# Reordering of the vector engine's codebook-slot work around the first LoRA add, and a split of the tensor engine's filler matmuls

A Trainium2 kernel in raw Bass, reviewed for correctness before it was run.

## The reference

~~~python
import numpy as np
import jax
import jax.numpy as jnp
def _softmax(x, axis=-1):
    return jax.nn.softmax(x, axis=axis)
def _gelu(x):
    return jax.nn.gelu(x, approximate=True)
def _silu(x):
    return jax.nn.silu(x)
def _sigmoid(x):
    return jax.nn.sigmoid(x)
def _layernorm(x, axis=-1, eps=1e-05):
    m = jnp.mean(x, axis=axis, keepdims=True)
    v = jnp.var(x, axis=axis, keepdims=True)
    return (x - m) / jnp.sqrt(v + eps)
def _scatter_add(tgt, idx, src, axis=0):
    return tgt.at[idx].add(src)
def _segment_sum(src, seg, n):
    return jax.ops.segment_sum(src, seg, n)
kernel_name = 'mk_cond_resid_d2_seqx_r8_1b612b'
def setup_inputs(seed: int=0):
    np.random.seed(seed)
    _w = jnp.asarray
    def _rec_inputs():
        import jax
        import jax.numpy as jnp
        _rk = jax.random.key(seed)
        x = -0.000125 + 0.9999 * jax.random.normal(jax.random.fold_in(_rk, 1), (64, 32, 512), jnp.float32)
        _lenS = 32 - jax.random.randint(jax.random.fold_in(_rk, 7), (64,), 0, max(1, 32 // 4) + 1, jnp.int32)
        _lenS2 = 32 - jax.random.randint(jax.random.fold_in(_rk, 8), (64,), 0, max(1, 32 // 4) + 1, jnp.int32)
        condB_codebook = -0.0625 + 0.715345 * jax.random.normal(jax.random.fold_in(_rk, 11), (64,), jnp.float32)
        itok_B_0_15 = jax.random.randint(jax.random.fold_in(_rk, 12), (64,), 0, 16, jnp.int32)
        return (x, condB_codebook, itok_B_0_15)
    x, condB_codebook, itok_B_0_15 = _rec_inputs()
    def _L0_cond_setup():
        import jax, jax.numpy as jnp
        import numpy as np
        GROUP = 128
        LORA_ALPHA = 32.0
        LORA_RANK = 64
        key = jax.random.key(seed)
        k1, k2, k3, k4 = jax.random.split(key, 4)
        O, I = (512, 512)
        x = jax.random.normal(k1, (4, 256, I), dtype=jnp.float32)
        weight = jax.random.normal(k2, (O, I), dtype=jnp.float32) * 0.02
        wg = weight.reshape(O, I // GROUP, GROUP)
        scale_log = jnp.log(jnp.clip(jnp.max(jnp.abs(wg), axis=2, keepdims=True), 1e-05))
        codebook = jnp.array([-1.0, -0.25, 0.0, 1.0], dtype=jnp.float32)
        lora_A = jax.random.normal(k3, (LORA_RANK, I), dtype=jnp.float32) * 0.02
        lora_B = jax.random.normal(k4, (O, LORA_RANK), dtype=jnp.float32) * 0.02
        return {'x': x, 'weight': weight, 'scale_log': scale_log, 'codebook': codebook, 'lora_A': lora_A, 'lora_B': lora_B}
    _L0_cond_all = _L0_cond_setup()
    _L0_cond_in = {k: v for k, v in _L0_cond_all.items() if k in ('weight', 'scale_log', 'lora_A', 'lora_B')}
    del _L0_cond_all
    def _L1_cond_setup():
        import jax, jax.numpy as jnp
        import numpy as np
        B, C, T = (64, 32, 512)
        S, D = (16, 32)
        key = jax.random.key(seed)
        k1, k2, k3 = jax.random.split(key, 3)
        x = jax.random.normal(k1, (B, C, T), dtype=jnp.float32)
        condition = jax.random.randint(k2, (B,), 0, S, dtype=jnp.int64)
        bound = float(np.sqrt(6.0 / C))
        weights = jax.random.uniform(k3, (S, C, D), dtype=jnp.float32, minval=-bound, maxval=bound)
        return {'x': x, 'condition': condition, 'weights': weights}
    _L1_cond_all = _L1_cond_setup()
    _L1_cond_in = {k: v for k, v in _L1_cond_all.items() if k in ('weights',)}
    del _L1_cond_all
    return {'x': x, 'condB_codebook': condB_codebook, 'itok_B_0_15': itok_B_0_15, 'L0_cond_weight': _L0_cond_in['weight'], 'L0_cond_scale_log': _L0_cond_in['scale_log'], 'L0_cond_lora_A': _L0_cond_in['lora_A'], 'L0_cond_lora_B': _L0_cond_in['lora_B'], 'L1_cond_weights': _L1_cond_in['weights']}
def reference(x, condB_codebook, itok_B_0_15, L0_cond_weight, L0_cond_scale_log, L0_cond_lora_A, L0_cond_lora_B, L1_cond_weights):
    import jax
    import jax.numpy as jnp
    def _L0_cond_ref(x, weight, scale_log, codebook, lora_A, lora_B):
        import jax, jax.numpy as jnp
        import numpy as np
        GROUP = 128
        LORA_ALPHA = 32.0
        LORA_RANK = 64
        O, I = weight.shape
        lora_delta = lora_B @ lora_A * (LORA_ALPHA / LORA_RANK)
        cb = codebook / jnp.clip(jnp.max(jnp.abs(codebook)), 1e-08)
        scale = jnp.exp(scale_log)
        wg = (weight + lora_delta).reshape(O, I // GROUP, GROUP)
        normalized = wg / scale
        thresholds = (cb[:-1] + cb[1:]) * 0.5
        idx = jnp.searchsorted(thresholds, normalized, side='left')
        quantized = cb[idx]
        w = jax.lax.stop_gradient(quantized - normalized) + normalized
        w_q = (w * scale).reshape(O, I)
        w_eff = w_q + lora_delta
        return x @ w_eff.T
    def _L1_cond_ref(x, condition, weights):
        import jax, jax.numpy as jnp
        import numpy as np
        B, C, T = (64, 32, 512)
        S, D = (16, 32)
        W = weights[condition]
        return jnp.einsum('bct,bcd->bdt', x, W)
    x = x + _L0_cond_ref(x, L0_cond_weight, L0_cond_scale_log, condB_codebook, L0_cond_lora_A, L0_cond_lora_B)
    x = x + _L1_cond_ref(x, itok_B_0_15, L1_cond_weights)
    return x
_drawn_inputs = setup_inputs
def setup_inputs(seed=0):
    import zlib
    import numpy as np
    out = dict(_drawn_inputs(seed))
    spreads = {}
    factors = {}
    for name, (base, spread) in spreads.items():
        noise = np.random.default_rng([zlib.crc32(name.encode()), seed]).standard_normal(out[name].shape)
        drawn = base * np.exp(spread * noise) if base else spread * noise
        out[name] = jnp.asarray(drawn.astype(out[name].dtype))
    for name, factor in factors.items():
        out[name] = (out[name] * factor).astype(out[name].dtype)
    return out
~~~

## The kernel before

This version passed the check below.

~~~python
from contextlib import ExitStack
import concourse.bass as bass
from concourse import mybir
ALU = mybir.AluOpType
ACT = mybir.ActivationFunctionType
F32 = mybir.dt.float32
F32R = mybir.dt.float32r
I32 = mybir.dt.int32
AX_X = mybir.AxisListType.X
P = 128
BIG = 1.5e38
SLOTS = 8
LORA_SCALE = 32.0 / 64.0
LOG2E = 1.4426950408889634
LN2_HI = 0.693359375
LN2_LO = -2.12194440e-4
ROUND = 1.5 * 2.0 ** 23 + 127.0
EXP_COEFFS = [1 / 5040.0, 1 / 720.0, 1 / 120.0, 1 / 24.0, 1 / 6.0, 0.5, 1.0]
def build(nc, x, codebook, tokens, weight, scale_log, lora_a, lora_b, experts, out):
    B, C, T = x.shape
    O, I = weight.shape
    R = lora_a.shape[0]
    L = codebook.shape[0]
    G = scale_log.shape[1]
    NE = experts.shape[0]
    PB = P // C
    RT = B * C // P
    OC = O // P
    IC = I // P
    HALVES = 2
    HO = O // HALVES
    UH = OC // HALVES
    NB_OUT = 3
    STORES = ((4, 4, 4, 4), (4, 4, 4, 2, 1, 1))
    LT = 2
    POOL_SLOTS = (4, 0)
    KEEP_WARM = 20
    WARM_UP = 10
    Z_FIRST = (11,1,1)
    EARLY = sum(Z_FIRST)
    TURN_AT = (12,14)
    assert G == IC and T == I and L == 64
    x_rows = x.rearrange("b c t -> (b c) t").rearrange("(r p) t -> p r t", p=P)
    out_rows = out.rearrange("b c t -> (b c) t").rearrange("(r p) t -> p r t", p=P)
    picked_dram = nc.dram_tensor("picked_dram", (B, C * C), F32, kind="Internal").ap()
    with ExitStack() as ctx:
        def sb(name, shape, dt=F32):
            return ctx.enter_context(nc.sbuf_tensor(name, shape, dt))
        def bank(name, shape):
            return ctx.enter_context(nc.psum_tensor(name, shape, F32))
        def sem(name):
            return ctx.enter_context(nc.semaphore(name))
        x_sb = sb("x_sb", [P, RT, T])
        w_sb = sb("w_sb", [P, OC, I])
        la_sb = sb("la_sb", [R, I])
        lb_sb = sb("lb_sb", [P, OC, R])
        slog = sb("slog", [P, OC, G])
        cb_raw = sb("cb_raw", [P, L])
        tok_sb = sb("tok_sb", [B, 1], I32)
        picked = sb("picked", [B, C * C])
        blocks = sb("blocks", [P, RT, P])
        ident = sb("ident", [P, P])
        cb = sb("cb", [P, L])
        half_cb = sb("half_cb", [P, L])
        cbmax = sb("cbmax", [P, 2])
        tree = sb("tree", [P, L + 1])
        used = sb("used", [P, L])
        unused = sb("unused", [P, L])
        level = sb("level", [P, L])
        held = sb("held", [P, L + 1])
        step = sb("step", [P, L])
        step_up = sb("step_up", [P, L])
        key = sb("key", [P, L])
        junk = sb("junk", [P, 1 + SLOTS, L])
        top = sb("top", [P, SLOTS])
        top_step = sb("top_step", [P, SLOTS])
        base = sb("base", [P, 1])
        count = sb("count", [P, 1])
        count_i = sb("count_i", [P, 1], I32)
        warm_sb = sb("warm_sb", [P, 1])
        NSC = OC * G
        e_x = sb("e_x", [P, NSC])
        e_t = sb("e_t", [P, NSC])
        e_k = sb("e_k", [P, NSC])
        e_r = sb("e_r", [P, NSC])
        e_2k = sb("e_2k", [P, NSC])
        e_p = sb("e_p", [P, 2, NSC])
        scale = sb("scale", [P, OC, G])
        rscale = sb("rscale", [P, OC, G])
        scale_diag = sb("scale_diag", [P, UH, G, P])
        HI = UH * I
        lbt = sb("lbt", [R, O])
        norm = sb("norm", [P, HI])
        jump = sb("jump", [P, 7, HI])
        acc = sb("acc", [P, HI])
        diff = acc
        quant = w_sb
        m_hi = sb("m_hi", [P, IC, O], F32R)
        m_lo = sb("m_lo", [P, IC, O], F32R)
        z_hi = sb("z_hi", [P, RT, IC, P], F32R)
        z_lo = sb("z_lo", [P, RT, IC, P], F32R)
        z_sb = x_sb
        out_sb = x_sb
        delta_ps = bank("delta_ps", [P, UH, I])
        turn_ps = bank("turn_ps", [P, IC, P])
        z_ps = [bank(f"z_ps{i}", [P, IC, P]) for i in range(2)]
        out_ps = bank("out_ps", [P, NB_OUT, 512])
        turn_bank = [turn_ps[:] if u != 1 else out_ps[:, 2].rearrange("p (i n) -> p i n", i=IC) for u in range(OC)]
        early_z = [z_ps[0][:], z_ps[1][:]] + [out_ps[:, k].rearrange("p (i n) -> p i n", i=IC) for k in range(2)]
        def z_bank_no(r):
            return r % (4 if r < EARLY else 2)
        lora_in = sem("lora_in")
        slog_in = sem("slog_in")
        cb_in = sem("cb_in")
        tok_in = sem("tok_in")
        w_in = [sem(f"w_in{u}") for u in range(OC)]
        XD = RT // LT
        x_in = [sem(f"x_in{i}") for i in range(XD)]
        picked_in = sem("picked_in")
        blocks_clear = sem("blocks_clear")
        picked_ready = sem("picked_ready")
        pool_step = sem("pool_step")
        ident_ready = sem("ident_ready")
        blocks_ready = sem("blocks_ready")
        lbt_turned = sem("lbt_turned")
        lbt_ready = sem("lbt_ready")
        delta_ready = sem("delta_ready")
        delta_used = sem("delta_used")
        picked_out = sem("picked_out")
        scale_ready = sem("scale_ready")
        scale_diag_ready = sem("scale_diag_ready")
        jump_ready = sem("jump_ready")
        pool_sum_ready = sem("pool_sum_ready")
        quant_ready = sem("quant_ready")
        warm = sem("warm")
        z_copied = sem("z_copied")
        turned = sem("turned")
        m_hi_ready = sem("m_hi_ready")
        m_lo_ready = sem("m_lo_ready")
        z_ready = sem("z_ready")
        z_hi_ready = sem("z_hi_ready")
        z_lo_ready = sem("z_lo_ready")
        out_ready = sem("out_ready")
        out_copied = sem("out_copied")
        stored = sem("stored")
        dve_step = sem("dve_step")
        search_step = sem("search_step")
        block = ctx.enter_context(nc.Block())
        @block.sync
        def _(sp):
            sp.dma_start(tok_sb[:], tokens.rearrange("(b o) -> b o", o=1)).then_inc(tok_in, 16)
            sp.dma_start(slog[:], scale_log.rearrange("(u p) g one -> p u (g one)", p=P)).then_inc(slog_in, 16)
            sp.dma_start(lb_sb[:], lora_b.rearrange("(u p) r -> p u r", p=P)).then_inc(lora_in, 16)
            sp.dma_start(la_sb[:], lora_a).then_inc(lora_in, 16)
            def load_w(u):
                sp.dma_start(w_sb[:, u], weight[u * P:(u + 1) * P]).then_inc(w_in[u], 16)
            def load_x(i):
                rows = slice(i * LT, (i + 1) * LT)
                sp.dma_start(x_sb[:, rows], x_rows[:, rows]).then_inc(x_in[i], 16)
            load_w(0)
            load_w(1)
            load_x(0)
            sp.wait_ge(picked_ready, 1)
            sp.dma_start(picked_dram, picked[:]).then_inc(picked_out, 16)
            load_x(1)
            sp.wait_ge(picked_out, 16)
            sp.wait_ge(blocks_clear, 1)
            for q in range(PB):
                sp.dma_start(blocks[q * C:(q + 1) * C, :, q * C:(q + 1) * C],
                             picked_dram.rearrange("(r q) (c d) -> q c r d", q=PB, c=C)[q]
                             ).then_inc(blocks_ready, 16)
            for i in range(2, XD):
                load_x(i)
                if i == XD // 2:
                    load_w(2)
                    load_w(3)
            sent = 0
            for h in range(HALVES):
                r = 0
                for k in STORES[h]:
                    sent += 1
                    sp.wait_ge(out_copied, h * RT + r + k)
                    sp.dma_start(out_rows[:, r:r + k, h * HO:(h + 1) * HO],
                                 out_sb[:, r:r + k, h * HO:(h + 1) * HO]).then_inc(stored, 16)
                    r += k
            sp.wait_ge(stored, 16 * sent)
        @block.gpsimd
        def _(pool):
            nc.gpsimd.memset(ident[:], 0.0).then_inc(pool_step, 1)
            pool.wait_ge(pool_step, 1)
            nc.gpsimd.affine_select(out=ident[:], in_=ident[:], compare_op=ALU.not_equal, fill=1.0, base=0,
                                    pattern=[[-1, P]], channel_multiplier=1).then_inc(ident_ready, 1)
            pool.wait_ge(tok_in, 16)
            nc.gpsimd.indirect_dma_start(picked[:], None, experts.rearrange("e c d -> e (c d)"),
                                         bass.IndirectOffsetOnAxis(ap=tok_sb[:, 0:1], axis=0)).then_inc(picked_in, 16)
            nc.gpsimd.memset(blocks[:], 0.0).then_inc(blocks_clear, 1)
            pool.wait_ge(picked_in, 16)
            diagonal = picked[:, 0:C * C:C + 1]
            nc.gpsimd.tensor_scalar(diagonal, diagonal, 1.0, None, ALU.add).then_inc(picked_ready, 1)
            for s in range(1, POOL_SLOTS[0]):
                pool.wait_ge(jump_ready, s + 1)
                if s > 1:
                    pool.wait_ge(pool_sum_ready, s - 1)
                nc.gpsimd.tensor_tensor(jump[:, 0], jump[:, 0], jump[:, s], ALU.add).then_inc(pool_sum_ready, 1)
            for r in range(RT):
                pool.wait_ge(z_copied, r + 1)
                flat = z_hi[:, r].rearrange("p i n -> p (i n)")
                nc.gpsimd.tensor_tensor(z_lo[:, r].rearrange("p i n -> p (i n)"), z_sb[:, r],
                                        flat.bitcast(F32), ALU.subtract).then_inc(z_lo_ready, 1)
        @block.scalar
        def _(act):
            act.dma_start(cb_raw[:], codebook.rearrange("(o l) -> o l", o=1).broadcast_to([P, L])
                          ).then_inc(cb_in, 16)
            act.wait_ge(ident_ready, 1)
            nc.scalar.activation(warm_sb[:], ident[:, 0:1], ACT.Copy).then_inc(warm, 1)
            act.wait_ge(lbt_turned, 1)
            nc.scalar.activation(lbt[:], turn_ps[0:R].rearrange("p a b -> p (a b)"), ACT.Copy,
                                 scale=LORA_SCALE).then_inc(lbt_ready, 1)
            act.wait_ge(scale_ready, 1)
            for u in range(UH):
                for g in range(G):
                    nc.scalar.activation(scale_diag[:, u, g], ident[:], ACT.Copy,
                                         scale=scale[:, u, g:g + 1]).then_inc(scale_diag_ready, 1)
            def high_z(r):
                act.wait_ge(z_ready, r + 1)
                bank = early_z[z_bank_no(r)]
                nc.scalar.activation(z_hi[:, r], bank, ACT.Copy).then_inc(z_hi_ready, 1)
                nc.scalar.activation(z_sb[:, r], bank.rearrange("p i n -> p (i n)"), ACT.Copy
                                     ).then_inc(z_copied, 1)
            def high_m(u):
                act.wait_ge(turned, u + 1)
                nc.scalar.activation(m_hi[:, :, u * P:(u + 1) * P], turn_bank[u], ACT.Copy).then_inc(m_hi_ready, 1)
            def copy_out(n):
                h, r = n // RT, n % RT
                act.wait_ge(out_ready, n + 1)
                nc.scalar.activation(out_sb[:, r, h * HO:(h + 1) * HO], out_ps[:, n % NB_OUT, 0:HO],
                                     ACT.Copy).then_inc(out_copied, 1)
            for u in range(UH):
                for r in range(sum(Z_FIRST[:u]), sum(Z_FIRST[:u + 1])):
                    high_z(r)
                high_m(u)
            for r in range(sum(Z_FIRST[:UH]), EARLY):
                high_z(r)
            for r in range(RT):
                if r + EARLY < RT:
                    high_z(r + EARLY)
                copy_out(r)
                if r == TURN_AT[0]:
                    high_m(2)
                if r == TURN_AT[1]:
                    high_m(3)
            for n in range(RT, 2 * RT):
                copy_out(n)
        @block.tensor
        def _(pe):
            pe.wait_ge(ident_ready, 1)
            for _ in range(WARM_UP):
                nc.tensor.matmul(delta_ps[:, 0, 0:P], ident[:], ident[:], start=True, stop=True)
            pe.wait_ge(lora_in, 32)
            for u in range(OC):
                last = nc.tensor.transpose(turn_ps[0:R, u, :], lb_sb[:, u, :], ident[:])
            last.then_inc(lbt_turned, 1)
            def delta(u):
                if u == 0:
                    pe.wait_ge(lbt_ready, 1)
                if u == UH:
                    pe.wait_ge(delta_used, 1)
                nc.tensor.matmul(delta_ps[:, u % UH], lbt[:, u * P:(u + 1) * P], la_sb[:], start=True,
                                 stop=True).then_inc(delta_ready, 1)
            def make_z(r):
                pe.wait_ge(x_in[r // (RT // XD)], 16)
                if r == 0:
                    pe.wait_ge(blocks_ready, 16 * PB)
                before = [t for t in range(r) if z_bank_no(t) == z_bank_no(r)]
                if before:
                    pe.wait_ge(z_copied, before[-1] + 1)
                for i in range(IC):
                    last = nc.tensor.matmul(early_z[z_bank_no(r)][:, i, :], x_sb[:, r, i * P:(i + 1) * P], blocks[:, r, :],
                                            start=True, stop=True)
                last.then_inc(z_ready, 1)
            def turn(u):
                pe.wait_ge(quant_ready, u + 1)
                if u == 0:
                    pe.wait_ge(scale_diag_ready, UH * G)
                if u >= UH:
                    pe.wait_ge(m_lo_ready, u if u > UH else 1)
                own = slice(u * P, (u + 1) * P)
                for i in range(IC):
                    chunk = slice(i * P, (i + 1) * P)
                    if u >= UH:
                        last = nc.tensor.transpose(turn_bank[u][:, i, :], quant[:, u, chunk], ident[:])
                        continue
                    nc.tensor.matmul(turn_bank[u][:, i, :], quant[:, u, chunk], scale_diag[:, u, i], start=True, stop=False)
                    if i == u:
                        nc.tensor.matmul(turn_bank[u][:, i, :], ident[:], ident[:], start=False, stop=False)
                    last = nc.tensor.matmul(turn_bank[u][:, i, :], la_sb[:, chunk], lbt[:, own], start=False, stop=True)
                last.then_inc(turned, 1)
            def product(n):
                h, r = n // RT, n % RT
                if r == 0:
                    pe.wait_ge(m_hi_ready, (h + 1) * UH)
                    pe.wait_ge(m_lo_ready, (h + 1) * UH)
                if h == 0:
                    pe.wait_ge(z_hi_ready, r + 1)
                    pe.wait_ge(z_lo_ready, r + 1)
                    before = [t for t in range(EARLY) if z_bank_no(t) == 2 + n]
                    if before:
                        pe.wait_ge(z_copied, before[-1] + 1)
                if n >= NB_OUT:
                    pe.wait_ge(out_copied, n - NB_OUT + 1)
                dst = out_ps[:, n % NB_OUT, 0:HO]
                cols = slice(h * HO, (h + 1) * HO)
                k = 0
                for i in range(IC):
                    for zz, mm in ((z_lo, m_hi), (z_hi, m_lo), (z_hi, m_hi)):
                        last = nc.tensor.matmul(dst, zz[:, r, i, :], mm[:, i, cols], start=(k == 0),
                                                stop=(k == 3 * IC - 1))
                        k += 1
                last.then_inc(out_ready, 1)
            delta(0)
            delta(1)
            delta(2)
            delta(3)
            for _ in range(KEEP_WARM):
                nc.tensor.matmul(out_ps[:, 2, 0:P], ident[:], ident[:], start=True, stop=True)
            make_z(0)
            for r in range(1, Z_FIRST[0]):
                make_z(r)
            turn(0)
            for r in range(Z_FIRST[0], sum(Z_FIRST[:2])):
                make_z(r)
            turn(1)
            for r in range(sum(Z_FIRST[:UH]), EARLY):
                make_z(r)
            for r in range(RT):
                if r + EARLY < RT:
                    make_z(r + EARLY)
                product(r)
                if r == TURN_AT[0]:
                    turn(2)
                if r == TURN_AT[1]:
                    turn(3)
            for n in range(RT, 2 * RT):
                product(n)
        @block.vector
        def _(dve):
            done = [0]
            def run(ins):
                done[0] += 1
                ins.then_inc(dve_step, 1)
                return done[0]
            def need(n):
                dve.wait_ge(dve_step, n)
            V = nc.vector
            dve.wait_ge(slog_in, 16)
            s_in = slog[:].rearrange("p u g -> p (u g)")
            a = run(V.tensor_scalar(e_x[:], s_in, -87.0, 88.0, ALU.max, ALU.min))
            dve.wait_ge(cb_in, 16)
            b = run(V.tensor_reduce(cbmax[:, 0:1], cb_raw[:], AX_X, ALU.max, apply_absolute_value=True))
            need(a)
            a = run(V.tensor_scalar(e_t[:], e_x[:], LOG2E, ROUND, ALU.mult, ALU.add))
            need(b)
            b = run(V.tensor_scalar(cbmax[:, 1:2], cbmax[:, 0:1], 1e-8, None, ALU.max))
            need(a)
            a = run(V.tensor_scalar(e_k[:], e_t[:], ROUND, None, ALU.subtract))
            need(b)
            b = run(V.reciprocal(cbmax[:, 0:1], cbmax[:, 1:2]))
            need(a)
            a = run(V.scalar_tensor_tensor(e_r[:], e_k[:], -LN2_HI, e_x[:], ALU.mult, ALU.add))
            need(b)
            b = run(V.tensor_scalar(cb[:], cb_raw[:], cbmax[:, 0:1], None, ALU.mult))
            need(a)
            a = run(V.scalar_tensor_tensor(e_r[:], e_k[:], -LN2_LO, e_r[:], ALU.mult, ALU.add))
            need(b)
            b = run(V.tensor_scalar(half_cb[:], cb[:], 0.5, None, ALU.mult))
            run(V.tensor_scalar(e_2k[:].bitcast(I32), e_t[:].bitcast(I32), 23, None, ALU.logical_shift_left))
            run(V.memset(tree[:, 0:1], -BIG))
            run(V.memset(tree[:, L:L + 1], BIG))
            run(V.memset(held[:, 0:1], 0.0))
            need(b)
            b = run(V.tensor_tensor(tree[:, 1:L], half_cb[:, 0:L - 1], half_cb[:, 1:L], ALU.add))
            need(a)
            a = run(V.tensor_scalar(e_p[:, 0], e_r[:], EXP_COEFFS[0], None, ALU.mult))
            n_exp = 1
            s = L // 4
            while s >= 1:
                nodes, low, high = tree[:, s:L:2 * s], tree[:, 0:L:2 * s], tree[:, 2 * s:L + 1:2 * s]
                need(b)
                b = run(V.tensor_tensor(nodes, nodes, low, ALU.max))
                need(a)
                a = run(V.scalar_tensor_tensor(e_p[:, n_exp % 2], e_p[:, (n_exp - 1) % 2], EXP_COEFFS[n_exp],
                                               e_r[:], ALU.add, ALU.mult))
                n_exp += 1
                need(b)
                b = run(V.tensor_tensor(nodes, nodes, high, ALU.min))
                s //= 2
            while n_exp < len(EXP_COEFFS):
                need(a)
                a = run(V.scalar_tensor_tensor(e_p[:, n_exp % 2], e_p[:, (n_exp - 1) % 2], EXP_COEFFS[n_exp],
                                               e_r[:], ALU.add, ALU.mult))
                n_exp += 1
            need(b)
            b = run(V.tensor_tensor(used[:], tree[:, 0:L], tree[:, 1:L + 1], ALU.is_lt))
            need(a)
            scale_flat = scale[:].rearrange("p u g -> p (u g)")
            a = run(V.scalar_tensor_tensor(scale_flat, e_p[:, (n_exp - 1) % 2], 1.0, e_2k[:], ALU.add, ALU.mult))
            need(b)
            b = run(V.tensor_scalar(unused[:], used[:], -1.0, 1.0, ALU.mult, ALU.add))
            b2 = run(V.tensor_tensor(level[:], used[:], cb[:], ALU.mult))
            k1 = run(V.tensor_scalar(key[:], used[:], 2 * BIG, -BIG, ALU.mult, ALU.add))
            need(a)
            a = run(V.reciprocal(rscale[:].rearrange("p u g -> p (u g)"), scale_flat))
            dve.sem_inc(scale_ready, 1)
            need(b2)
            b = run(V.tensor_tensor_scan(held[:, 1:L + 1], unused[:], level[:], 0.0, ALU.mult, ALU.add))
            need(k1)
            k1 = run(V.tensor_tensor(key[:], key[:], tree[:, 0:L], ALU.min))
            need(b)
            b = run(V.tensor_tensor(step[:], held[:, 1:L + 1], held[:, 0:L], ALU.subtract))
            need(k1)
            k1 = run(V.max(top[:], key[:]))
            need(b)
            b = run(V.scalar_tensor_tensor(step_up[:], tree[:, 0:L], -BIG, step[:], ALU.is_gt, ALU.mult))
            run(V.scalar_tensor_tensor(junk[:, 0], tree[:, 0:L], -BIG, step[:], ALU.is_equal, ALU.mult,
                                       accum_out=base[:]))
            c = run(V.tensor_reduce(count[:], used[:], AX_X, ALU.add))
            need(max(k1, b))
            for s in range(SLOTS):
                slots_known = run(V.scalar_tensor_tensor(junk[:, 1 + s], key[:], top[:, s:s + 1], step_up[:],
                                                         ALU.is_equal, ALU.mult, accum_out=top_step[:, s:s + 1]))
            need(c)
            run(V.tensor_copy(count_i[:], count[:]))
            delta_flat = delta_ps[:].rearrange("p u i -> p (u i)")
            used_levels = []
            def half_of_w(h):
                return w_sb[:, h * UH:(h + 1) * UH].rearrange("p u i -> p (u i)")
            def by_scale(flat):
                return flat.rearrange("p (k i) -> p k i", i=I // G)
            def of_groups(scales, h):
                one = scales[:, h * UH:(h + 1) * UH].rearrange("p u (g o) -> p (u g) o", o=1)
                return one.broadcast_to([P, UH * G, I // G])
            def add_lora(h):
                for u in range(h * UH, (h + 1) * UH):
                    dve.wait_ge(w_in[u], 16)
                dve.wait_ge(delta_ready, (h + 1) * UH)
                return run(V.tensor_tensor(half_of_w(h), half_of_w(h), delta_flat, ALU.add))
            def normalize(h, lora_added):
                need(lora_added)
                if h == 0:
                    dve.sem_inc(delta_used, 1)
                return run(V.tensor_tensor(by_scale(norm[:]), by_scale(half_of_w(h)), of_groups(rscale, h),
                                           ALU.mult))
            def quantize(h, normalized):
                need(normalized)
                added = {}
                def place(s):
                    return s if s < 4 else 4 + (s - 4) % 3
                def step_over(s):
                    if s - 3 in added and s >= 7:
                        need(added[s - 3])
                    return V.tensor_scalar(jump[:, place(s)], norm[:], top[:, s:s + 1], top_step[:, s:s + 1],
                                           ALU.is_gt, ALU.mult)
                for s in range(POOL_SLOTS[h]):
                    step_over(s).then_inc(jump_ready, 1)
                mine = range(POOL_SLOTS[h], SLOTS)
                j = {s: run(step_over(s)) for s in mine[0:3]}
                need(j[mine[1]])
                a = run(V.scalar_tensor_tensor(acc[:], jump[:, place(mine[0])], base[:, 0:1],
                                               jump[:, place(mine[1])], ALU.add, ALU.add))
                added[mine[0]] = added[mine[1]] = a
                for s in mine[2:]:
                    if s + 1 in mine:
                        j[s + 1] = run(step_over(s + 1))
                    need(max(j[s], a))
                    a = added[s] = run(V.tensor_tensor(acc[:], acc[:], jump[:, place(s)], ALU.add))
                if h == 0:
                    need(slots_known + 1)
                    used_levels.append(dve.value_load(count_i[0:1, 0:1], min_val=1, max_val=L))
                if POOL_SLOTS[h]:
                    need(a)
                    dve.wait_ge(pool_sum_ready, POOL_SLOTS[h] - 1)
                    a = run(V.tensor_tensor(acc[:], acc[:], jump[:, 0], ALU.add))
                need(a)
                with dve.If(used_levels[0] > SLOTS + 1):
                    first = h * (2 * L + 1)
                    V.memset(acc[:], 0.0).then_inc(search_step, 1)
                    with dve.Fori(0, L) as k:
                        V.tensor_scalar(jump[:, 0], norm[:], tree[:, bass.ds(k, 1)], step[:, bass.ds(k, 1)],
                                        ALU.is_gt, ALU.mult).then_inc(search_step, 1)
                        dve.wait_ge(search_step, k * 2 + (first + 2))
                        V.tensor_tensor(acc[:], acc[:], jump[:, 0], ALU.add).then_inc(search_step, 1)
                        dve.wait_ge(search_step, k * 2 + (first + 3))
                if h == 0:
                    for u in range(UH):
                        cols = slice(u * I, (u + 1) * I)
                        n = run(V.tensor_tensor(diff[:, cols], acc[:, cols], norm[:, cols], ALU.subtract))
                        need(n)
                        V.tensor_tensor(quant[:, u], diff[:, cols], norm[:, cols], ALU.add).then_inc(quant_ready, 1)
                    return
                n = run(V.tensor_tensor(diff[:], acc[:], norm[:], ALU.subtract))
                need(n)
                n = run(V.tensor_tensor(acc[:], diff[:], norm[:], ALU.add))
                need(n)
                n = run(V.tensor_tensor(by_scale(norm[:]), by_scale(acc[:]), of_groups(scale, h), ALU.mult))
                need(n)
                for v in range(UH):
                    u = h * UH + v
                    n = run(V.tensor_tensor(quant[:, u], norm[:, v * I:(v + 1) * I], delta_ps[:, v], ALU.add))
                    need(n)
                    own = quant[:, u, u * P:(u + 1) * P]
                    V.tensor_tensor(own, own, ident[:], ALU.add).then_inc(quant_ready, 1)
            def low_m(u):
                dve.wait_ge(m_hi_ready, u + 1)
                cols = slice(u * P, (u + 1) * P)
                V.tensor_tensor(m_lo[:, :, cols], turn_bank[u], m_hi[:, :, cols].bitcast(F32),
                                ALU.subtract).then_inc(m_lo_ready, 1)
            quantize(0, normalize(0, add_lora(0)))
            lora_added = add_lora(1)
            low_m(0)
            normalized = normalize(1, lora_added)
            low_m(1)
            quantize(1, normalized)
            low_m(2)
            low_m(3)
INPUTS = ["x", "condB_codebook", "itok_B_0_15", "L0_cond_weight", "L0_cond_scale_log", "L0_cond_lora_A",
          "L0_cond_lora_B", "L1_cond_weights"]
def kernel(**inputs):
    import numpy as np
    import concourse.bacc as bacc
    from concourse.bass_utils import run_bass_kernel_spmd
    nc = bacc.Bacc("TRN2", target_bir_lowering=False, num_devices=1)
    arrays, args = {}, []
    for name in INPUTS:
        a = np.ascontiguousarray(inputs[name])
        arrays[f"in_{name}"] = a
        args.append(nc.dram_tensor(f"in_{name}", a.shape, mybir.dt.from_np(a.dtype), kind="ExternalInput").ap())
    shape = inputs["x"].shape
    args.append(nc.dram_tensor("out_0", shape, F32, kind="ExternalOutput").ap())
    build(nc, *args)
    r = run_bass_kernel_spmd(nc, [arrays], core_ids=[0])
    return r.results[0]["out_0"]
~~~

## The change

The change lets the first half of the weights receive its LoRA delta before the eight slot-step reductions run. The delta banks are then handed back to the tensor engine after one slot instruction instead of after the whole slot loop, so `delta(2)` and `delta(3)` can start earlier. The remaining slot work and the count conversion fill the time around the normalisation. The filler matmuls that keep the tensor engine's clock up are cut from 20 to 10, with four placed in the wait before `delta(2)` and six after `delta(3)`.

~~~diff
--- before.py
+++ after.py
@@ -33,9 +33,9 @@
     NB_OUT = 3
     STORES = ((4, 4, 4, 4), (4, 4, 4, 2, 1, 1))
     LT = 2
     POOL_SLOTS = (4, 0)
-    KEEP_WARM = 20
+    KEEP_WARM = (4,6)
     WARM_UP = 10
     Z_FIRST = (11,1,1)
     EARLY = sum(Z_FIRST)
     TURN_AT = (12,14)
@@ -318,11 +318,13 @@
                         k += 1
                 last.then_inc(out_ready, 1)
             delta(0)
             delta(1)
+            for _ in range(KEEP_WARM[0]):
+                nc.tensor.matmul(out_ps[:, 2, 0:P], ident[:], ident[:], start=True, stop=True)
             delta(2)
             delta(3)
-            for _ in range(KEEP_WARM):
+            for _ in range(KEEP_WARM[1]):
                 nc.tensor.matmul(out_ps[:, 2, 0:P], ident[:], ident[:], start=True, stop=True)
             make_z(0)
             for r in range(1, Z_FIRST[0]):
                 make_z(r)
@@ -423,14 +425,8 @@
             b = run(V.scalar_tensor_tensor(step_up[:], tree[:, 0:L], -BIG, step[:], ALU.is_gt, ALU.mult))
             run(V.scalar_tensor_tensor(junk[:, 0], tree[:, 0:L], -BIG, step[:], ALU.is_equal, ALU.mult,
                                        accum_out=base[:]))
             c = run(V.tensor_reduce(count[:], used[:], AX_X, ALU.add))
-            need(max(k1, b))
-            for s in range(SLOTS):
-                slots_known = run(V.scalar_tensor_tensor(junk[:, 1 + s], key[:], top[:, s:s + 1], step_up[:],
-                                                         ALU.is_equal, ALU.mult, accum_out=top_step[:, s:s + 1]))
-            need(c)
-            run(V.tensor_copy(count_i[:], count[:]))
             delta_flat = delta_ps[:].rearrange("p u i -> p (u i)")
             used_levels = []
             def half_of_w(h):
                 return w_sb[:, h * UH:(h + 1) * UH].rearrange("p u i -> p (u i)")
@@ -445,10 +441,8 @@
                 dve.wait_ge(delta_ready, (h + 1) * UH)
                 return run(V.tensor_tensor(half_of_w(h), half_of_w(h), delta_flat, ALU.add))
             def normalize(h, lora_added):
                 need(lora_added)
-                if h == 0:
-                    dve.sem_inc(delta_used, 1)
                 return run(V.tensor_tensor(by_scale(norm[:]), by_scale(half_of_w(h)), of_groups(rscale, h),
                                            ALU.mult))
             def quantize(h, normalized):
                 need(normalized)
@@ -473,9 +467,9 @@
                         j[s + 1] = run(step_over(s + 1))
                     need(max(j[s], a))
                     a = added[s] = run(V.tensor_tensor(acc[:], acc[:], jump[:, place(s)], ALU.add))
                 if h == 0:
-                    need(slots_known + 1)
+                    need(levels_counted)
                     used_levels.append(dve.value_load(count_i[0:1, 0:1], min_val=1, max_val=L))
                 if POOL_SLOTS[h]:
                     need(a)
                     dve.wait_ge(pool_sum_ready, POOL_SLOTS[h] - 1)
@@ -513,9 +507,20 @@
                 dve.wait_ge(m_hi_ready, u + 1)
                 cols = slice(u * P, (u + 1) * P)
                 V.tensor_tensor(m_lo[:, :, cols], turn_bank[u], m_hi[:, :, cols].bitcast(F32),
                                 ALU.subtract).then_inc(m_lo_ready, 1)
-            quantize(0, normalize(0, add_lora(0)))
+            lora_added = add_lora(0)
+            need(max(k1, b))
+            for s in range(SLOTS):
+                slots_known = run(V.scalar_tensor_tensor(junk[:, 1 + s], key[:], top[:, s:s + 1], step_up[:],
+                                                         ALU.is_equal, ALU.mult, accum_out=top_step[:, s:s + 1]))
+                if s == 0:
+                    need(lora_added)
+                    dve.sem_inc(delta_used, 1)
+            normalized = normalize(0, lora_added)
+            need(c)
+            levels_counted = run(V.tensor_copy(count_i[:], count[:]))
+            quantize(0, normalized)
             lora_added = add_lora(1)
             low_m(0)
             normalized = normalize(1, lora_added)
             low_m(1)
~~~

## The check

The check is the build for the chip, then a run in the instruction-level simulator with its race detector on. The run must end, and the outputs must be finite and agree with the reference within bounds. The ways it can end:

A. it passes
B. a data race: two accesses to the same memory (SBUF, PSUM or DRAM) that nothing orders, a PSUM bank conflict among them
C. a semaphore race: a wait that different increments can meet, or an increment or clear that is not ordered with a wait and can change what the wait sees
D. deadlock or hang: instructions wait on each other for ever, whether the build finds the cycle, the simulator stops, or the run times out
E. NaN or inf turns up in an output or on the way
F. wrong values: finite, but they differ from the reference by more than the check allows
G. a read of memory that was never written or still holds another tile's data, or an access out of bounds
H. the build refuses the kernel: no space, an operand or instruction that the hardware rules do not allow, or a check of the builder such as low-precision accumulation
I. the chip stops the program with an error

## The review, before the run

**Vector step numbers.** Counting `run` calls gives `top` = 42 (`k1`), `step_up` = 43 (`b`), the `base` accumulation = 44 and `count` = 45 (`c`).
- Before: slots 46–53, count copy 54, LoRA add 55, normalise 56.
- Now: LoRA add 46, slots 47–54, normalise 55, count copy 56.

The total is still 56, so every later step keeps its number.

**Slot inputs and outputs.** The slots read `key`, `top` and `step_up`. `need(max(k1, b))` waits for 43, and the last write of `key` is 40. None of `k1`, `b` or `c` is reassigned between its old and new use: what intervenes, function definitions and `add_lora(0)` among it, assigns none of them. Each slot writes its own `junk[:, 1 + s]` row and its own `top_step` column.

Their consumer is `step_over`, after `need(normalized)`, which waits for 55. That covers slot 54 and also `base` at 44. This was the likeliest loss in the move, because `normalize` itself now waits only for 46. However, `normalize` reads only `w_sb` and `rscale` (38), so it does not need the slots.

**Count register.** The old `need(slots_known + 1)` named the copy by position. In the new order, 54 + 1 would name the normalise, not the copy. The change replaces it with `need(levels_counted)`, which waits for 56, the copy itself, before `value_load`. `levels_counted` is assigned in the enclosing function before `quantize(0, normalized)` is called, so the closure resolves. `need(c)` stands before the copy.

**`delta_ps` reuse (least trust).** The vector engine reads both banks in the add at step 46, and `delta(2)` overwrites bank 0 after `pe.wait_ge(delta_used, 1)`. The increment now sits inside the loop, under `if s == 0`, after `need(lora_added)`. It therefore fires once and only after step 46 has completed. Slot 47 may still be in flight at that moment, but it touches neither `delta_ps` nor `w_sb`. `delta(3)` follows `delta(2)` on the same queue. `normalize` no longer increments, so there is no second increment. `add_lora(1)` still waits for `delta_ready` at 4.

**Deadlock.** `add_lora(0)` waits for `w_in[0]`, `w_in[1]` and `delta_ready` at 2. The first two deltas depend on `lbt_ready`, which depends on the transposes, the LoRA loads and `ident_ready`. None of these needs the moved slots. `scale_ready` is raised after step 38, ahead of the new wait. The four filler matmuls wait on nothing. `delta(2)` waits on `delta_used`, which needs only step 46 to complete and step 47 to issue. No cycle exists.

**Filler matmuls and PSUM.** Both loops write `out_ps[:, 2, 0:P]`. Early z tiles use `out_ps` banks 0 and 1 only. Bank 2 is next written by `turn(1)` and first read by `high_m(1)` after `turned` reaches 2. All filler precedes that in the same tensor queue. Each filler is a closed group, and `turn(1)` begins each chunk with `start=True`, so leftover written-bits do not matter. `KEEP_WARM` is now a tuple and both uses index it.

**In-place weights.** `normalize(0, lora_added)` still waits for the add before reading `half_of_w(0)`. `norm` has no earlier reader or writer.

**GpSimd handshake.** `jump_ready` and `pool_sum_ready` are untouched. The slot jumps are still issued after `need(normalized)`.

**Build.** No operand, shape, dtype or allocation changes. All moved vector instructions start at partition 0.

**Numerics.** The same operations run on the same operands, and the filler results are never read. Values should be identical to the passing version.

**Unchanged parts.** Loads, z products, stores and the second half of `quantize` are as they were. What remains is a timing shift that could expose something latent, but the orderings there are by semaphore or, between tensor instructions, by the order of the tensor queue.

Chances: A 95%, B 1.5%, C 1%, D 0.7%, E 0.2%, F 0.8%, G 0.3%, H 0.4%, I 0.1%.

Forecast: A.

## The result

The version passed the check.

## An earlier try

An earlier version of this change failed with a data race:

~~~text
PsumBankConflict: PSUM bank conflict (core 0): DVE READ(delta_ps) and the earlier PE WRITE(delta_ps) both use PSUM bank 0, partitions 0-31, and nothing orders them: the earlier instruction is PE instruction #23 and engine DVE is only synchronized with PE instructions through #18. Two engines may not access one 2048-byte PSUM bank within the same 32-partition quadrant at the same time, reads included and whether or not their bytes overlap (here partitions 0-127 on PE and 0-127 on DVE): the bank is one single-ported RAM per partition and the hardware does not arbitrate. On trn2 the NEFF runs to completion and NRT reports TRAINIUM_NC_ERROR_TYPE_PSUM_COLLISION (NRT_EXEC_COMPLETED_WITH_ERR, code 1004), a colliding read can return corrupted data and a colliding Activation or DVE write is mostly dropped; measured for every pairing of a PE write, an Activation read or write and a DVE read or write in one block, clean across quadrants and across banks. Order the two with a semaphore wait, or put them on different banks. (neuron-cc's scheduler fences such pairs, in a pass concourse does not run; Tile serializes the accesses to each PSUM bank.)
[cut]
~~~

From that version to this one:

~~~diff
--- before.py
+++ after.py
@@ -34,7 +34,7 @@
     STORES = ((4, 4, 4, 4), (4, 4, 4, 2, 1, 1))
     LT = 2
     POOL_SLOTS = (4, 0)
-    KEEP_WARM = (4, 6)
+    KEEP_WARM = (4,6)
     WARM_UP = 10
     Z_FIRST = (11,1,1)
     EARLY = sum(Z_FIRST)
@@ -319,8 +319,6 @@
                 last.then_inc(out_ready, 1)
             delta(0)
             delta(1)
-            delta(2)
-            delta(3)
             for _ in range(KEEP_WARM[0]):
                 nc.tensor.matmul(out_ps[:, 2, 0:P], ident[:], ident[:], start=True, stop=True)
             delta(2)
~~~

## Which parts matter

Each of these was run through the same check:

- the change without its part at lines 427 to 432 (from `need(max(k1, b))`) of the kernel before: failed with a data race ("RaceCondition: Single-core race (core 0) / WRITE(junk) without proper synchronization with prior op WRITE(junk) which is DVE instruction #46, but this WRITE is only synchronized with DVE instructions through #45. / Prior Instruction I-984 : DVE TensorScalarPtr wait:S[dve_step]>=43 out=[dt.float32@junk_set+64:[[576, 128], [1, 64]], dt.float32@top_step_set:[[8, 128], [1, 1]]] in=[dt.float32@key_set:[[64, 128], [1, 64]], dt.float32@top_set:[[8, 128], [1, 1]], dt.float32@step_up_set:[[64, 128], [1, 64]]] op0=AluOpType.is_equal reverse0=False op1=AluOpType.mu")

## Why

**Handing the delta banks back.** `delta(2)` overwrites bank 0 of `delta_ps`, which `add_lora(0)` reads. The tensor queue stops at `pe.wait_ge(delta_used, 1)`. The only increment now left stands behind `need(lora_added)`, under `if s == 0`, so it fires once, after vector step 46 has finished. Slot 47 may still be running at that moment, but it touches only `key`, `top`, `step_up`, `junk` and `top_step`. An increment placed before that `need` would let the tensor engine write a bank the vector engine is still reading (not run).

**The count of deltas.** `add_lora(1)` waits for `delta_ready` at `(h + 1) * UH`, which is 4. That is sound here because exactly four deltas exist and the fourth is the last write to the banks; a further delta that nothing orders against the reads would break it.

The earlier try shows this. It kept the old `delta(2)` and `delta(3)` and added a second pair after the four fillers, six deltas in all. Counting tensor instructions from 1, the warm-up is 1–10, the transposes 11–14 and the first four deltas 15–18. The fillers are 19–22, and the second `delta(2)` is 23. The report names #23 as the write and #18 as the last instruction the vector engine is synchronised with, which agrees. The wait for 4 is met by the first `delta(3)`.

The second `delta(2)` finds `delta_used` already at 1 and runs without waiting. Its write is therefore unordered with the vector engine's next read of bank 0, which by this count is the add in `add_lora(1)`. Removing the extra pair restored the match, and the version passed.

**The slot loop.** As its waits stand, it must exist once. With the old copy left in place, the check reported a race between two writes of `junk`. Vector instruction #46 is slot 0 of the old copy. Slot 0 of the new copy writes the same `junk[:, 1]`, yet the highest wait before it on vector steps is `need(c)`, which covers 45. The numbers match the step count in the review. The `need(max(k1, b))` in front of the moved loop orders its inputs only, since no write of `junk[:, 1]` used to precede it.

**Slot results.** `step_over` reads `top_step` after `need(normalized)`. The normalise is step 55, issued after slots 47–54, so the wait covers them. `normalize` waits only for 46, but reads only `w_sb` and `rscale`.

**Count register.** The copy moved from step 54 to step 56. `need(levels_counted)` names it directly. The old `need(slots_known + 1)` would now have meant step 55, the normalise, and so would not have named the copy. By this count no early read of `count_i` follows from that here, because the adds into `acc` in `quantize` have already waited for step 62 before `value_load` (not run).

**Fillers.** Both loops write `out_ps[:, 2, 0:P]`. The next user of that bank is `turn(1)`, later in the same tensor queue, and its first matmul on each chunk has `start=True`.

**Not settled.** No run isolates `need(lora_added)`, `levels_counted` or either filler count. The check gives no timing, so whether fewer fillers still keep the array busy is not shown. Nothing printed tells whether the branch `used_levels[0] > SLOTS + 1` was taken.

## On a chip

The pass says nothing of speed: the Trainium skill's page "TensorE: Matmul & The Clock Gate" says the array drops to half clock after an idle window of about 3.4 µs, so whether ten fillers in two groups keep it warm is left to a profile. For correctness the orderings rest on the semaphore waits in the code and on the order within each engine's queue, not on instruction timing; no run shown here was made on a chip.

## The review in hindsight

The forecast was right. The deciding step was the renumbering of the vector steps: add at 46, slots at 47–54, normalise at 55, copy at 56. From it followed that `need(normalized)` still covers the slots and that `slots_known + 1` would no longer have named the copy. The tool's `#46` and `>=43` in the run with a part left out agree with the review's count for the old order: slot 0 at 46 and `step_up` at 43.

The review ranked `delta_ps` as the place to trust least, and the earlier try failed on that very tensor. It checked that `delta_used` has one increment and that `add_lora(1)` still waits for 4. It did not write out that `delta` is called exactly four times, which is the other half of that count and the half the earlier try broke. The code under review does satisfy it, so the gap cost nothing.

## What to carry to other kernels

When calls are moved rather than added, check that the old copy is gone: a threshold such as 4 orders a reader against only the first four increments, and a repeated producer behind it is unordered unless something else orders it. Both failing runs here were a duplicated piece of work, one seen as a PSUM bank conflict and one as a write-after-write race. Where waits use running step numbers, recount after the move and look for any wait that names its producer by position.
